# A change to a kernel

A Trainium2 kernel in raw Bass. Each change is traced through the code before it is run; then its result is given, and at the end why.

## The inputs

From the reference program:

~~~python
kernel_name = 'mk_gnn_resnorm_d4_gnn_r32_83a416'
~~~

The reference program's inputs, by name, type and shape:

~~~text
x: float32 [50000, 128]
src: int32 [50000]
dst: int32 [50000]
edge_attr_64: float32 [50000, 64]
edge_type_100: int32 [50000]
L0_gnn_W: float32 [128, 256]
L0_gnn_b: float32 [128]
L1_gnn_W_edge: float32 [192, 128]
L1_gnn_b_edge: float32 [128]
L1_gnn_W_mlp: float32 [256, 128]
L1_gnn_b_mlp: float32 [128]
L2_gnn_basis_weights: float32 [4, 128, 128]
L2_gnn_coefficients: float32 [100, 4]
L2_gnn_loop_weight: float32 [128, 128]
L3_gnn_W: float32 [128, 128]
L3_gnn_att_src: float32 [4, 32]
L3_gnn_att_dst: float32 [4, 32]
L3_gnn_bias: float32 [128]
L3_gnn_bn_gamma: float32 [128]
L3_gnn_bn_beta: float32 [128]
L3_gnn_ln_gamma: float32 [128]
L3_gnn_ln_beta: float32 [128]
L3_gnn_res_W: float32 [128, 128]
L3_gnn_res_b: float32 [128]
L3_gnn_bnres_gamma: float32 [128]
L3_gnn_bnres_beta: float32 [128]
~~~

## The kernel

This version passes the check below. Parts that the changes do not touch are left out, as marked.

~~~python
import concourse.bass as bass
from concourse import mybir
from contextlib import ExitStack
N = 50000
F = 128
P = 128
K = 4
CH = P * K
NCH = -(-N // CH)
NP = NCH * CH
LAST = N - (NCH - 1) * CH
LO = 512
HI = NP // LO
# ... lines 14 to 17 left out
NBASE = 4
EF = 64
SLOTS = 8
# ... lines 21 to 29 left out
def run_chunks(eng, *stages):
    most = max(lag for _, lag in stages)
    head = 1 + -(-most // SLOTS)
    whole = NCH // SLOTS
    def steps(ts):
        for t in ts:
            for work, lag in stages:
                c = t - lag
                if 0 <= c < NCH:
                    work(c, c // SLOTS, c % SLOTS)
    steps(range(head * SLOTS))
    with eng.Fori(head, whole) as i:
        for v in range(SLOTS):
            for work, lag in stages:
                q = i + (v - lag) // SLOTS
                work(i * SLOTS + (v - lag), q, (v - lag) % SLOTS)
    steps(range(whole * SLOTS, NCH + most))
def reused(c, n):
    return not (isinstance(c, int) and c < n)
class Room:
# ... lines 50 to 52 left out
    def sb(self, name, shape, dt=fp32):
        return self.ctx.enter_context(self.nc.sbuf_tensor(f"{self.tag}_{name}", shape, dt))
    def ps(self, name, shape=(P, 512)):
        return self.ctx.enter_context(self.nc.psum_tensor(f"{self.tag}_ps_{name}", list(shape), fp32))
    def sem(self, name):
        self.used.append(self.nc.alloc_semaphore(f"{self.tag}_{name}"))
        return self.used[-1]
# ... lines 60 to 75 left out
def prepare(nc, D, S):
    with ExitStack() as ctx:
# ... lines 78 to 93 left out
        s_store = r.sem("store")
# ... lines 95 to 113 left out
        def _(dve):
# ... lines 115 to 117 left out
            dve.tensor_scalar(gate[:, :], keep[:, :], -1.0, BIG, ALU.add, ALU.mult).then_inc(s_keep, 1)
# ... lines 119 to 129 left out
        def _(pool):
# ... lines 131 to 134 left out
            pool.memset(S["ones"][:, :], 1.0).then_inc(s_id, 1)
            pool.memset(S["eps"][:, :], EPS).then_inc(s_id, 1)
            pool.memset(S["ident"][:, :], 0.0).then_inc(s_id, 1)
            pool.wait_ge(s_id, 5)
            pool.affine_select(out=S["ident"][:, :], in_=S["ident"][:, :], compare_op=ALU.not_equal, fill=1.0,
                               base=0, pattern=[[-1, P]], channel_multiplier=1).then_inc(s_id, 1)
            pool.affine_select(out=S["head"][:, :], in_=S["ones"][:, 0:H], compare_op=ALU.is_ge, fill=0.0,
                               base=0, pattern=[[-HC, H]], channel_multiplier=1).then_inc(s_id, 1)
            pool.affine_select(out=S["head_first"][:, :], in_=S["ones"][:, 0:H], compare_op=ALU.is_equal, fill=0.0,
# ... lines 144 to 147 left out
            pool.affine_select(out=S["before"][:, :], in_=S["ones"][:, 0:P], compare_op=ALU.is_gt, fill=0.0,
                               base=0, pattern=[[1, P]], channel_multiplier=-1).then_inc(s_id, 1)
def edge_sum_rows(nc, D, S):
    with ExitStack() as ctx:
# ... lines 152 to 165 left out
        deg = r.sb("deg", [HI, LO])
        ps_src = [r.ps(f"src{i}") for i in range(2)]
        ps_out = [r.ps(f"out{i}") for i in range(2)]
        ps_count = r.ps("count")
        ps_off = r.ps("off")
# ... lines 171 to 173 left out
        s_store = r.sems("store")
        s_turned = r.sem("turned")
        s_scan = r.sem("scan")
        s_back = r.sem("back")
# ... lines 178 to 182 left out
        s_deg = r.sem("deg")
# ... lines 184 to 186 left out
        def _(sp):
            def load_idx(c, q, u):
# ... lines 189 to 197 left out
            def store(c, q, u):
# ... lines 199 to 201 left out
            run_chunks(sp, (load_idx, 0), (load_keep, 1), (store, 5))
# ... lines 203 to 206 left out
            sp.dma_start(D["deg"].rearrange("(h l) -> h l", l=LO), deg[:, :]).then_inc(s_idx[0], 16)
# ... lines 208 to 217 left out
        def _(pe):
            def turn(c, q, u):
# ... lines 220 to 223 left out
                for k in range(K):
                    ins = pe.transpose(bank[:, k, :], src[:, u, k * F:(k + 1) * F], S["ident"][:, :])
# ... lines 226 to 234 left out
            def back(c, q, u):
                pe.wait_ge(s_scan, c + 1)
                if reused(c, 2):
                    pe.wait_ge(s_out, c - 1)
                cols = run[:, u, :].rearrange("f (p k) -> f k p", k=K)
                for k in range(K):
                    ins = pe.transpose(ps_out[u % 2][:, k * F:(k + 1) * F], cols[:, k, :], S["ident"][:, :])
                ins.then_inc(s_back, 1)
            run_chunks(pe, (turn, 0), (tally, 1), (back, 1))
# ... lines 244 to 246 left out
        def _(dve):
# ... lines 248 to 255 left out
            def scan(c, q, u):
                dve.wait_ge(s_turned, c + 1)
                dve.wait_ge(s_keep[u], 16 * (q + 1))
                if reused(c, SLOTS):
                    dve.wait_ge(s_back, c - SLOTS + 1)
# ... lines 261 to 264 left out
                dve.tensor_tensor_scan(run[:, u, :], keep[:, u, :], ps_src[u % 2][:, :], carry, ALU.mult, ALU.add).then_inc(s_scan, 1)
# ... lines 266 to 269 left out
            dve.tensor_tensor_scan(cum[:, :], S["ones"][0:HI, :], count[:, :], 0.0, ALU.mult, ALU.add).then_inc(s_cnt, 1)
            dve.tensor_scalar(deg[:, :], count[:, :], 1.0, None, ALU.max).then_inc(s_deg, 1)
# ... lines 272 to 275 left out
            dve.tensor_scalar(last[:, :], cum[:, :], before_me[:, 0:1], -1.0 - NP, ALU.add, ALU.add).then_inc(s_cnt, 1)
            dve.wait_ge(s_cnt, 5)
            dve.tensor_tensor(cum[:, :], last[:, :], has[:, :], ALU.mult).then_inc(s_cnt, 1)
            dve.wait_ge(s_cnt, 6)
            dve.tensor_scalar(index[:, :], cum[:, :], float(NP), None, ALU.add).then_inc(s_deg, 1)
        @block.scalar
        def _(act):
            def leave(c, q, u):
                act.wait_ge(s_back, c + 1)
# ... lines 285 to 290 left out
        ins = dve.bn_stats(stats[:, k * 6:(k + 1) * 6], x[:, k * F:(k + 1) * F])
# ... lines 292 to 295 left out
        ins = dve.bn_aggr(mv[:, k, :], stats[:, k * 6:(k + 1) * 6])
    return ins
def row_affine(act, out, x, scale, shift):
    for k in range(K):
        ins = act.activation(out[:, k * F:(k + 1) * F], x[:, k * F:(k + 1) * F], ACT.Identity,
                             bias=shift[:, k:k + 1], scale=scale[:, k:k + 1])
    return ins
def node_mean(nc, D, S):
    with ExitStack() as ctx:
# ... lines 305 to 311 stand in the diff
        mean = r.sb("mean", [P, 2, CH])
        x = r.sb("x", [P, SLOTS, CH])
        xT = r.sb("xT", [P, 2, CH])
        mT = r.sb("mT", [P, 2, CH])
        junk = r.sb("junk", [P, CH])
        ss = r.sb("ss", [P, SLOTS, K])
        nrm = r.sb("nrm", [P, SLOTS, K])
        rn = r.sb("rn", [P, SLOTS, K])
        y = r.sb("y", [P, SLOTS, CH])
        stats = r.sb("stats", [P, SLOTS, K * 6])
        mv = r.sb("mv", [P, SLOTS, K, 2])
        sd = r.sb("sd", [P, SLOTS, K])
# ... lines 324 to 333 stand in the diff
        s_idx = r.sems("idx")
        s_x = r.sems("x")
        s_deg = r.sems("deg")
        s_agg = r.sems("agg")
        s_store = r.sems("store")
        s_rd = r.sem("rd")
        s_mean = r.sem("mean")
# ... lines 341 to 346 stand in the diff
        s_y = r.sem("y")
        s_st = r.sem("st")
        s_mv = r.sem("mv")
        s_sd = r.sem("sd")
# ... lines 351 to 356 left out
        def _(sp):
            def load_idx(c, q, u):
# ... lines 359 to 362 left out
            def load_x(c, q, u):
                if reused(c, SLOTS):
                    sp.wait_ge(s_y, c - SLOTS + 1)
                sp.nop(nofuse=True)
                sp.dma_start(x[:, u, :], rows(D["x0"], c)).then_inc(s_x[u], 16)
                if reused(c, SLOTS):
                    sp.wait_ge(s_rd, c - SLOTS + 1)
                sp.nop(nofuse=True)
                sp.dma_start(deg[:, u, :], vec(D["deg"], c)).then_inc(s_deg[u], 16)
            def store(c, q, u):
# ... lines 373 to 379 stand in the diff
        def _(pool):
            def fetch(c, q, u):
                pool.wait_ge(s_idx[u], 16 * (q + 1))
                if reused(c, SLOTS):
# ... lines 384 to 387 left out
        def _(pe):
            pe.wait_ge(s_w, 32)
            for h in range(2):
                ins = pe.transpose(ps_x[0][:, h * F:(h + 1) * F], w[:, h * F:(h + 1) * F], S["ident"][:, :])
            ins.then_inc(s_wps, 1)
            def turn(c, q, u):
# ... lines 394 to 398 left out
                for k in range(K):
                    pe.transpose(ps_x[u % 2][:, k * P:(k + 1) * P], x[:, u, k * F:(k + 1) * F], S["ident"][:, :])
                pe.wait_ge(s_mean, c + 1)
                for k in range(K):
                    ins = pe.transpose(ps_m[u % 2][:, k * P:(k + 1) * P], mean[:, u % 2, k * F:(k + 1) * F], S["ident"][:, :])
                ins.then_inc(s_turned, 1)
# ... lines 405 to 422 stand in the diff
                act.wait_ge(s_turned, c + 1)
                if reused(c, 2):
                    act.wait_ge(s_mm, c - 1)
# ... lines 426 to 434 stand in the diff
                act.activation(nrm[:, u, :], ss[:, u, :], ACT.Sqrt).then_inc(s_nrm, 1)
            def deviation(c, q, u):
                act.wait_ge(s_mv, c + 1)
                act.activation(sd[:, u, :], mv[:, u, :, 1], ACT.Sqrt, bias=S["eps"][:, 0:1]).then_inc(s_sd, 1)
            def normalise(c, q, u):
                act.wait_ge(s_shift, c + 1)
# ... lines 441 to 454 stand in the diff
            def scale(c, q, u):
                dve.wait_ge(s_rd, c + 1)
                dve.wait_ge(s_agg[u], 16 * K * (q + 1))
                if reused(c, 2):
# ... lines 459 to 465 stand in the diff
                dve.reciprocal(rn[:, u, :], nrm[:, u, :]).then_inc(s_rn, 1)
            def inverse(c, q, u):
                dve.wait_ge(s_sd, c + 1)
                dve.reciprocal(rs[:, u, :], sd[:, u, :]).then_inc(s_rs, 1)
            def residual(c, q, u):
                dve.wait_ge(s_rn, 2 * c + 2)
                if reused(c, SLOTS):
# ... lines 473 to 479 stand in the diff
                dve.scalar_tensor_tensor(shift[:, u, :], mv[:, u, :, 0], -1.0, rs[:, u, :], ALU.mult, ALU.mult).then_inc(s_shift, 1)
            def statistics(c, q, u):
                dve.wait_ge(s_y, c + 1)
                row_stats(dve, y[:, u, :], stats[:, u, :]).then_inc(s_st, 1)
# ... lines 484 to 491 stand in the diff
        wd = r.sb("wd", [P, F])
        we = r.sb("we", [EF, F])
        b = r.sb("b", [P, 1])
# ... lines 495 to 506 left out
        hid = r.sb("hid", [P, 2, CH])
# ... lines 508 to 510 left out
        ps_d = [r.ps(f"d{i}") for i in range(2)]
        ps_f = [r.ps(f"f{i}") for i in range(2)]
        ps_h = [r.ps(f"h{i}") for i in range(2)]
        ps_o = r.ps("o")
        ps_c = r.ps("c")
        s_w = r.sem("w")
# ... lines 517 to 520 left out
        s_store = r.sems("store")
# ... lines 522 to 529 left out
        s_mm = r.sem("mm")
        s_hid = r.sem("hid")
        s_ef = r.sem("ef")
        s_scan = r.sem("scan")
        s_back = r.sem("back")
# ... lines 535 to 538 left out
        def _(sp):
            def load_idx(c, q, u):
# ... lines 541 to 558 left out
            def store(c, q, u):
# ... lines 560 to 566 left out
            run_chunks(sp, (load_idx, 0), (load_rest, 1), (store_coef, 4), (store, 5))
# ... lines 568 to 580 left out
        def _(dve):
# ... lines 582 to 586 left out
            def scan(c, q, u):
                dve.wait_ge(s_hid, c + 1)
                dve.tensor_tensor(ef[:, u % 2, :], dT[:, u, :], hid[:, u % 2, :], ALU.add).then_inc(s_ef, 1)
                dve.wait_ge(s_ef, c + 1)
                dve.wait_ge(s_gate[u], 16 * (q + 1))
                if reused(c, SLOTS):
                    dve.wait_ge(s_back, c - SLOTS + 1)
# ... lines 594 to 597 left out
                dve.tensor_tensor_scan(run[:, u, :], gate[:, u, :], ef[:, u % 2, :], carry, ALU.add, ALU.max).then_inc(s_scan, 1)
# ... lines 599 to 605 left out
        def _(pe):
            pe.wait_ge(s_w, 64)
            def turn(c, q, u):
# ... lines 609 to 613 left out
                for k in range(K):
                    pe.transpose(bank[:, k, :], diff[:, u % 2, k * F:(k + 1) * F], S["ident"][:, :])
                bank = ps_f[u % 2][0:EF, :].rearrange("f (p k) -> f k p", k=K)
                for k in range(K):
                    ins = pe.transpose(bank[:, k, :], feat[:, u, k * EF:(k + 1) * EF], S["ident"][:, :])
                ins.then_inc(s_turned, 1)
            def multiply(c, q, u):
                pe.wait_ge(s_T, c + 1)
                if reused(c, 2):
                    pe.wait_ge(s_hid, c - 1)
                pe.matmul(ps_h[u % 2][:, :], wd[:, :], dT[:, u, :], start=True, stop=False)
                pe.matmul(ps_h[u % 2][:, :], we[:, :], fT[:, u % 2, :], start=False, stop=True).then_inc(s_mm, 1)
            def back(c, q, u):
                pe.wait_ge(s_scan, c + 1)
                if reused(c, 1):
                    pe.wait_ge(s_out, c)
                cols = run[:, u, :].rearrange("f (p k) -> f k p", k=K)
                for k in range(K):
                    ins = pe.transpose(ps_o[:, k * F:(k + 1) * F], cols[:, k, :], S["ident"][:, :])
                ins.then_inc(s_back, 1)
# ... lines 634 to 641 left out
            run_chunks(pe, (turn, 0), (multiply, 1), (back, 2), (coefficients, 2))
        @block.scalar
        def _(act):
            act.dma_start(wd[:, :], D["L1_gnn_W_edge"][0:F, :]).then_inc(s_w, 16)
            act.dma_start(we[:, :], D["L1_gnn_W_edge"][F:F + EF, :]).then_inc(s_w, 16)
            act.dma_start(b[:, :], D["L1_gnn_b_edge"].unsqueeze(1)).then_inc(s_w, 16)
            act.dma_start(coef[:, :], D["L2_gnn_coefficients"]).then_inc(s_w, 16)
            act.wait_ge(s_w, 64)
            def copy(c, q, u):
# ... lines 651 to 653 left out
                if reused(c, 2):
                    act.wait_ge(s_mm, c - 1)
                act.activation(fT[:, u % 2, :], ps_f[u % 2][0:EF, :], ACT.Copy)
                act.activation(dT[:, u, :], ps_d[u % 2][:, :], ACT.Copy).then_inc(s_T, 1)
            def hidden(c, q, u):
                act.wait_ge(s_mm, c + 1)
                if reused(c, 2):
                    act.wait_ge(s_ef, c - 1)
                act.activation(hid[:, u % 2, :], ps_h[u % 2][:, :], ACT.Relu, bias=b[:, 0:1]).then_inc(s_hid, 1)
            def leave(c, q, u):
                act.wait_ge(s_back, c + 1)
                if reused(c, SLOTS):
                    act.wait_ge(s_store[u], 16 * q)
                act.activation(out[:, u, :], ps_o[:, :], ACT.Copy).then_inc(s_out, 1)
# ... lines 668 to 670 left out
                    act.wait_ge(s_coef_store[u], 16 * q)
                act.activation(edge_coef[:, u, :], ps_c[:, 0:K * NBASE], ACT.Copy).then_inc(s_coef_out, 1)
            run_chunks(act, (copy, 0), (hidden, 1), (leave, 2), (leave_coef, 2))
def node_mlp(nc, D, S):
# ... lines 675 to 681 stand in the diff
        xT = r.sb("xT", [P, 2, CH])
        mT = r.sb("mT", [P, 2, CH])
        hid = r.sb("hid", [P, 2, CH])
        y = r.sb("y", [P, SLOTS, CH])
        stats = r.sb("stats", [P, SLOTS, K * 6])
        mv = r.sb("mv", [P, SLOTS, K, 2])
        sd = r.sb("sd", [P, SLOTS, K])
        rs = r.sb("rs", [P, SLOTS, K])
        out = r.sb("out", [P, SLOTS, CH])
# ... lines 691 to 696 stand in the diff
        s_agg = r.sems("agg")
        s_store = r.sems("store")
        s_turned = r.sem("turned")
# ... lines 700 to 705 stand in the diff
        s_sd = r.sem("sd")
        s_rs = r.sem("rs")
        s_out = r.sem("out")
        ctx.callback(r.close)
        block = ctx.enter_context(nc.Block())
        @block.sync
        def _(sp):
            def load_idx(c, q, u):
# ... lines 714 to 717 left out
            def load_x(c, q, u):
                if reused(c, SLOTS):
                    sp.wait_ge(s_y, c - SLOTS + 1)
                sp.nop(nofuse=True)
                sp.dma_start(x[:, u, :], rows(D["x1"], c)).then_inc(s_x[u], 16)
            def store(c, q, u):
# ... lines 724 to 730 stand in the diff
        def _(pool):
            def fetch(c, q, u):
                pool.wait_ge(s_idx[u], 16 * (q + 1))
                if reused(c, SLOTS):
# ... lines 735 to 738 left out
        def _(pe):
            pe.wait_ge(s_w, 48)
            def turn(c, q, u):
# ... lines 742 to 744 left out
                for k in range(K):
                    pe.transpose(ps_x[u % 2][:, k * P:(k + 1) * P], x[:, u, k * F:(k + 1) * F], S["ident"][:, :])
                pe.wait_ge(s_agg[u], 16 * K * (q + 1))
                for k in range(K):
                    ins = pe.transpose(ps_m[u % 2][:, k * P:(k + 1) * P], agg[:, u, k * F:(k + 1) * F], S["ident"][:, :])
                ins.then_inc(s_turned, 1)
            def multiply(c, q, u):
# ... lines 752 to 769 stand in the diff
                    act.wait_ge(s_mm, c - 1)
# ... lines 771 to 790 stand in the diff
            def moments(c, q, u):
                dve.wait_ge(s_st, c + 1)
                row_moments(dve, stats[:, u, :], mv[:, u, :, :]).then_inc(s_mv, 1)
            def inverse(c, q, u):
                dve.wait_ge(s_sd, c + 1)
                dve.reciprocal(rs[:, u, :], sd[:, u, :]).then_inc(s_rs, 1)
            def normalise(c, q, u):
                dve.wait_ge(s_rs, c + 1)
                if reused(c, SLOTS):
                    dve.wait_ge(s_store[u], 16 * q)
                for k in range(K):
# ... lines 802 to 808 stand in the diff
        basis = r.sb("basis", [P, NBASE * F])
        idx = r.sb("idx", [P, SLOTS, K], i32)
        keep = r.sb("keep", [P, SLOTS, CH], bf16)
        coef = r.sb("coef", [P, SLOTS, K * NBASE])
        src = r.sb("src", [P, SLOTS, CH])
        xT = r.sb("xT", [P, 2, CH])
# ... lines 815 to 818 left out
        ps_x = r.ps("x")
        ps_y = [r.ps(f"y{k}") for k in range(K)]
        ps_m = [r.ps(f"m{i}") for i in range(2)]
        ps_o = r.ps("o")
        s_w = r.sem("w")
# ... lines 824 to 827 left out
        s_store = r.sems("store")
        s_turned = r.sem("turned")
        s_T = r.sem("T")
        s_mm = r.sem("mm")
# ... lines 832 to 834 left out
        s_mT = r.sem("mT")
        s_scan = r.sem("scan")
        s_back = r.sem("back")
# ... lines 838 to 841 left out
        def _(sp):
            def load_idx(c, q, u):
# ... lines 844 to 856 left out
            def store(c, q, u):
# ... lines 858 to 860 left out
            run_chunks(sp, (load_idx, 0), (load_rest, 1), (store, 7))
# ... lines 862 to 872 left out
        def _(pe):
            pe.wait_ge(s_w, 16 * NBASE)
            def turn(c, q, u):
# ... lines 876 to 878 left out
                for k in range(K):
                    ins = pe.transpose(ps_x[:, k * P:(k + 1) * P], src[:, u, k * F:(k + 1) * F], S["ident"][:, :])
                ins.then_inc(s_turned, 1)
            def multiply(c, q, u):
                pe.wait_ge(s_T, c + 1)
                for k in range(K):
                    if reused(c, 1):
                        pe.wait_ge(s_msg, K * (c - 1) + k + 1)
                    pe.matmul(ps_y[k][:, :], xT[:, u % 2, k * P:(k + 1) * P], basis[:, :], start=True, stop=True).then_inc(s_mm, 1)
            def turn_message(c, q, u):
# ... lines 889 to 892 left out
                for k in range(K):
                    ins = pe.transpose(bank[:, k, :], msg[:, u % 2, k * F:(k + 1) * F], S["ident"][:, :])
                ins.then_inc(s_mT, 1)
            def back(c, q, u):
                pe.wait_ge(s_scan, c + 1)
                if reused(c, 1):
                    pe.wait_ge(s_out, c)
                cols = run[:, u, :].rearrange("f (p k) -> f k p", k=K)
                for k in range(K):
                    ins = pe.transpose(ps_o[:, k * F:(k + 1) * F], cols[:, k, :], S["ident"][:, :])
                ins.then_inc(s_back, 1)
            run_chunks(pe, (turn, 0), (multiply, 1), (turn_message, 2), (back, 4))
        @block.scalar
        def _(act):
            for b in range(NBASE):
                act.dma_start(basis[:, b * F:(b + 1) * F], D["L2_gnn_basis_weights"][b, :, :]).then_inc(s_w, 16)
            def copy(c, q, u):
                act.wait_ge(s_turned, c + 1)
                if reused(c, 2):
                    act.wait_ge(s_mm, K * (c - 1))
                act.activation(xT[:, u % 2, :], ps_x[:, :], ACT.Copy).then_inc(s_T, 1)
            def first(c, q, u):
                act.wait_ge(s_coef[u], 16 * (q + 1))
                for k in range(K):
                    act.wait_ge(s_mm, K * c + k + 1)
                    if reused(c, 1):
                        act.wait_ge(s_part, 2 * K * (c - 1) + 2 * (k // 2) * 2 + k % 2 + 1)
                    act.activation(part[:, 0, k * F:(k + 1) * F], ps_y[k][:, 0:F], ACT.Copy,
                                   scale=coef[:, u, k * NBASE:k * NBASE + 1]).then_inc(s_first, 1)
            def leave(c, q, u):
                act.wait_ge(s_back, c + 1)
                if reused(c, SLOTS):
                    act.wait_ge(s_store[u], 16 * q)
                act.activation(out[:, u, :], ps_o[:, :], ACT.Copy).then_inc(s_out, 1)
            run_chunks(act, (copy, 0), (first, 1), (leave, 4))
        @block.vector
        def _(dve):
            def combine(c, q, u):
                for pair in range(K // 2):
                    for b in range(1, NBASE):
                        for k in (2 * pair, 2 * pair + 1):
# ... lines 934 to 941 left out
                            ins = dve.scalar_tensor_tensor(into, ps_y[k][:, b * F:(b + 1) * F],
                                                           coef[:, u, k * NBASE + b:k * NBASE + b + 1],
                                                           part[:, b - 1, f], ALU.mult, ALU.add)
                            ins.then_inc(s_msg if b == NBASE - 1 else s_part, 1)
            def scan(c, q, u):
                dve.wait_ge(s_mT, c + 1)
                dve.wait_ge(s_keep[u], 16 * (q + 1))
                if reused(c, SLOTS):
                    dve.wait_ge(s_back, c - SLOTS + 1)
# ... lines 951 to 954 left out
                dve.tensor_tensor_scan(run[:, u, :], keep[:, u, :], ps_m[u % 2][:, :], carry, ALU.mult, ALU.add).then_inc(s_scan, 1)
            run_chunks(dve, (combine, 1), (scan, 3))
def node_relations(nc, D, S):
    with ExitStack() as ctx:
# ... lines 959 to 966 left out
        deg = r.sb("deg", [P, SLOTS, K])
        sdeg = r.sb("sdeg", [P, SLOTS, K])
        rdeg = r.sb("rdeg", [P, SLOTS, K])
        agg = r.sb("agg", [P, SLOTS, CH])
        x = r.sb("x", [P, SLOTS, CH])
        xT = r.sb("xT", [P, 2, CH])
# ... lines 973 to 983 left out
        ps_o = [r.ps(f"o{i}") for i in range(2)]
# ... lines 985 to 987 left out
        s_w = r.sem("w")
# ... lines 989 to 995 left out
        s_deg = r.sems("deg")
        s_agg = r.sems("agg")
        s_store = r.sems("store")
        s_tab_store = r.sems("tab_store")
        s_sdeg = r.sem("sdeg")
        s_rdeg = r.sem("rdeg")
        s_turned = r.sem("turned")
        s_T = r.sem("T")
        s_mm = r.sem("mm")
        s_pre = r.sem("pre")
        s_y = r.sem("y")
# ... lines 1007 to 1021 left out
        def _(sp):
            def load_idx(c, q, u):
# ... lines 1024 to 1027 left out
            def load_x(c, q, u):
                if reused(c, SLOTS):
                    sp.wait_ge(s_y, c - SLOTS + 1)
# ... lines 1031 to 1035 left out
                sp.dma_start(deg[:, u, :], vec(D["deg"], c)).then_inc(s_deg[u], 16)
            def store(c, q, u):
# ... lines 1038 to 1059 left out
        def _(pe):
            pe.wait_ge(s_w, 80)
            pe.transpose(ps_h[0][:, 0:P], w[:, :], S["ident"][:, :]).then_inc(s_wps, 1)
# ... lines 1063 to 1065 left out
            def turn(c, q, u):
# ... lines 1067 to 1072 left out
            def multiply(c, q, u):
# ... lines 1074 to 1079 left out
                ins.then_inc(s_mm, 1)
# ... lines 1081 to 1105 left out
        def _(act):
            act.dma_start(loop[:, :], D["L2_gnn_loop_weight"]).then_inc(s_w, 16)
            act.dma_start(w[:, :], D["L3_gnn_W"]).then_inc(s_w, 16)
            act.dma_start(S["res_w"][:, :], D["L3_gnn_res_W"]).then_inc(s_w, 16)
            act.dma_start(att[:, 0:1], D["L3_gnn_att_src"].rearrange("h c -> (h c)").unsqueeze(1)).then_inc(s_w, 16)
            act.dma_start(att[:, 1:2], D["L3_gnn_att_dst"].rearrange("h c -> (h c)").unsqueeze(1)).then_inc(s_w, 16)
            act.wait_ge(s_wps, 1)
            act.activation(wT[:, :], ps_h[0][:, 0:P], ACT.Copy).then_inc(s_wT, 1)
            act.wait_ge(s_w, 80)
# ... lines 1115 to 1117 left out
            def root(c, q, u):
# ... lines 1119 to 1121 left out
                act.activation(sdeg[:, u, :], deg[:, u, :], ACT.Sqrt).then_inc(s_sdeg, 1)
            def copy(c, q, u):
                act.wait_ge(s_turned, c + 1)
                if reused(c, 2):
                    act.wait_ge(s_mm, c - 1)
                act.activation(xT[:, u % 2, :], ps_x[:, :], ACT.Copy).then_inc(s_T, 1)
            def deviation(c, q, u):
                act.wait_ge(s_mv, c + 1)
                act.activation(sd[:, u, :], mv[:, u, :, 1], ACT.Sqrt, bias=S["eps"][:, 0:1]).then_inc(s_sd, 1)
# ... lines 1131 to 1143 left out
            def normalise(c, q, u):
# ... lines 1145 to 1151 left out
        def _(dve):
            dve.wait_ge(s_w, 80)
            for j in range(2):
                dve.tensor_scalar(heads[:, j * H:(j + 1) * H], S["head"][:, :], att[:, j:j + 1], None, ALU.mult).then_inc(s_heads, 1)
            def invert(c, q, u):
# ... lines 1157 to 1159 left out
                dve.reciprocal(rdeg[:, u, :], sdeg[:, u, :]).then_inc(s_rdeg, 1)
            def residual(c, q, u):
                dve.wait_ge(s_mm, c + 1)
# ... lines 1163 to 1168 left out
            def inverse(c, q, u):
                dve.wait_ge(s_sd, c + 1)
                dve.reciprocal(rs[:, u, :], sd[:, u, :]).then_inc(s_rs, 1)
            def relu_add(c, q, u):
# ... lines 1173 to 1175 left out
                dve.scalar_tensor_tensor(y[:, u, :], pre[:, u % 2, :], 0.0, x[:, u, :], ALU.max, ALU.add).then_inc(s_y, 1)
            def shifts(c, q, u):
                dve.wait_ge(s_rs, c + 1)
                dve.scalar_tensor_tensor(shift[:, u, :], mv[:, u, :, 0], -1.0, rs[:, u, :], ALU.mult, ALU.mult).then_inc(s_shift, 1)
            def row_statistics(c, q, u):
                dve.wait_ge(s_y, c + 1)
                row_stats(dve, y[:, u, :], stats[:, u, :]).then_inc(s_st, 1)
            def moments(c, q, u):
                dve.wait_ge(s_st, c + 1)
                row_moments(dve, stats[:, u, :], mv[:, u, :, :]).then_inc(s_mv, 1)
            def statistics(c, q, u):
# ... lines 1187 to 1194 left out
def edge_attention(nc, D, S):
    with ExitStack() as ctx:
# ... lines 1197 to 1214 left out
        ps_o = [r.ps(f"o{i}") for i in range(2)]
# ... lines 1216 to 1219 left out
        s_store = r.sems("store")
# ... lines 1221 to 1231 left out
        s_back = r.sem("back")
# ... lines 1233 to 1236 left out
        def _(sp):
            def load_idx(c, q, u):
# ... lines 1239 to 1248 left out
            def store(c, q, u):
# ... lines 1250 to 1266 left out
        def _(dve):
            dve.memset(top[:, 0, 0:1], -BIG).then_inc(s_first, 1)
            def logits(c, q, u):
# ... lines 1270 to 1272 left out
                dve.tensor_tensor(lin[:, u % 2, :, :], a_src, a_dst, ALU.add).then_inc(s_lin, 1)
                dve.wait_ge(s_lin, c + 1)
                dve.scalar_tensor_tensor(logit[:, u % 2, :, :], lin[:, u % 2, :, :], 0.2, lin[:, u % 2, :, :], ALU.mult, ALU.max).then_inc(s_logit, 1)
            def maximum(c, q, u):
                dve.wait_ge(s_turned, c + 1)
                dve.wait_ge(s_gate[u], 16 * (q + 1))
                if reused(c, 1):
                    if reused(c, SLOTS):
                        dve.wait_ge(s_back, c - SLOTS + 1)
# ... lines 1282 to 1284 left out
                dve.tensor_tensor_scan(top[:, u, 1:CH + 1], gate[:, u, :], ps_a[u % 2][:, :], top[:, u, 0:1], ALU.add, ALU.max).then_inc(s_top, 1)
# ... lines 1286 to 1288 left out
                dve.tensor_tensor(moved[:, u % 2, :], top[:, u, 0:CH], gate[:, u, :], ALU.add).then_inc(s_moved, 1)
# ... lines 1290 to 1292 left out
            def sums(c, q, u):
                dve.wait_ge(s_exp, c + 1)
                dve.tensor_tensor(wrow[:, u % 2, :], grow[:, u % 2, 1, :], ps_h[u % 2][:, :], ALU.mult).then_inc(s_wrow, 1)
                if reused(c, SLOTS):
                    dve.wait_ge(s_back, c - SLOTS + 1)
# ... lines 1298 to 1302 left out
                dve.tensor_tensor_scan(den[:, u, :], decay[:, u % 2, 1, :], grow[:, u % 2, 1, :], first, ALU.mult, ALU.add).then_inc(s_scan, 1)
                dve.wait_ge(s_wrow, c + 1)
                dve.tensor_tensor_scan(num[:, u, :], decay[:, u % 2, 1, :], wrow[:, u % 2, :], second, ALU.mult, ALU.add).then_inc(s_scan, 1)
            run_chunks(dve, (logits, 0), (maximum, 1), (sums, 2))
        @block.tensor
        def _(pe):
            def turn(c, q, u):
# ... lines 1310 to 1320 left out
            def back(c, q, u):
                pe.wait_ge(s_scan, 2 * (c + 1))
                if reused(c, 2):
                    pe.wait_ge(s_out, c - 1)
                cols = num[:, u, :].rearrange("f (p k) -> f k p", k=K)
                for k in range(K):
                    pe.transpose(ps_o[u % 2][:, k * F:(k + 1) * F], cols[:, k, :], S["ident"][:, :])
                cols = [t.rearrange("f (p k) -> f k p", k=K) for t in (den[:, u, :], top[:, u, 1:CH + 1])]
                for k in range(K):
                    for j in range(2):
                        at = (2 * k + j) * H
                        ins = pe.matmul(ps_d[u % 2][:, at:at + H], cols[j][:, k, :], S["head_first"][:, :], start=True, stop=True)
                ins.then_inc(s_back, 1)
            run_chunks(pe, (turn, 0), (back, 3))
        @block.scalar
        def _(act):
            def widen(c, q, u):
# ... lines 1338 to 1341 left out
                act.activation(wide[:, u % 2, :, :].rearrange("p k (h c) -> p (k h) c", h=H),
                               flat.unsqueeze(2).to_broadcast([P, K * H, HC]), ACT.Copy).then_inc(s_wide, 1)
# ... lines 1344 to 1349 left out
            def leave(c, q, u):
                act.wait_ge(s_back, c + 1)
# ... lines 1352 to 1358 left out
def node_attention(nc, D, S):
    with ExitStack() as ctx:
        r = Room(nc, ctx, "n3")
        bias = r.sb("bias", [P, 1])
# ... lines 1363 to 1371 left out
        s_bias = r.sem("bias")
# ... lines 1373 to 1375 left out
        s_store = r.sems("store")
# ... lines 1377 to 1382 left out
        s_mm = r.sem("mm")
# ... lines 1384 to 1388 left out
        def _(sp):
            def load_idx(c, q, u):
# ... lines 1391 to 1399 left out
            def store(c, q, u):
# ... lines 1401 to 1415 left out
        def _(dve):
# ... lines 1417 to 1420 left out
            def exponents(c, q, u):
# ... lines 1422 to 1424 left out
                dve.tensor_tensor(four("lin", v), cut(own, u, F, F + H), cut(own, u, F + H, W3), ALU.add).then_inc(s_step, 1)
                dve.wait_ge(s_step, 3 * c + 1)
                dve.scalar_tensor_tensor(four("logit", v), four("lin", v), 0.2, four("lin", v), ALU.mult, ALU.max).then_inc(s_step, 1)
# ... lines 1428 to 1433 left out
            def weigh(c, q, u):
# ... lines 1435 to 1437 left out
                dve.tensor_tensor(four("den", v), cut(agg, u, F, F + H), pair[:, 0, :, :], ALU.mult).then_inc(s_fold, 1)
                dve.wait_ge(s_fold, 3 * c + 1)
                dve.tensor_tensor(four("den", v), four("den", v), pair[:, 1, :, :], ALU.add).then_inc(s_fold, 1)
                dve.wait_ge(s_fold, 3 * c + 2)
                dve.reciprocal(four("rden", v), four("den", v)).then_inc(s_fold, 1)
# ... lines 1443 to 1448 left out
                if reused(c, 2):
                    dve.wait_ge(s_mm, c - 1)
# ... lines 1451 to 1455 left out
            def statistics(c, q, u):
# ... lines 1457 to 1463 left out
        def _(act):
            act.dma_start(bias[:, :], D["L3_gnn_bias"].unsqueeze(1)).then_inc(s_bias, 16)
# ... lines 1466 to 1469 left out
            def leave(c, q, u):
                act.wait_ge(s_mm, c + 1)
# ... lines 1472 to 1474 left out
                act.activation(out[:, u, :], ps_t[u % 2][:, :], ACT.Identity, bias=bias[:, 0:1]).then_inc(s_out, 1)
# ... lines 1476 to 1478 left out
        def _(pe):
            def add(c, q, u):
# ... lines 1481 to 1487 left out
                ins.then_inc(s_mm, 1)
            run_chunks(pe, (add, 1))
def finish(nc, D, S):
    with ExitStack() as ctx:
# ... lines 1492 to 1512 left out
        xT = r.sb("xT", [P, 2, CH])
# ... lines 1514 to 1533 left out
        s_store = r.sems("store")
# ... lines 1535 to 1545 left out
        s_mm = r.sem("mm")
        s_sum = r.sem("sum")
        s_relu = r.sem("relu")
        s_y = r.sem("y")
# ... lines 1550 to 1554 left out
        def _(sp):
            for j, name in enumerate(("bn_gamma", "bn_beta", "ln_gamma", "ln_beta", "res_b", "bnres_gamma", "bnres_beta")):
                sp.dma_start(cols[:, j:j + 1], D[f"L3_gnn_{name}"].unsqueeze(1)).then_inc(s_cols, 16)
# ... lines 1558 to 1562 left out
            def load_x(c, q, u):
# ... lines 1564 to 1567 left out
            def store(c, q, u):
# ... lines 1569 to 1576 left out
        def _(pool):
# ... lines 1578 to 1583 left out
            def residual(c, q, u):
# ... lines 1585 to 1622 left out
                dve.tensor_scalar(diag[:, j, :], S["ident"][:, :], vecs[:, 2 + j:3 + j], None, ALU.mult).then_inc(s_diag, 1)
# ... lines 1624 to 1670 left out
        def _(act):
            act.wait_ge(s_aggr, 1)
            act.activation(dev[:, :], mvs[:, :, 1], ACT.Sqrt, bias=S["eps"][:, 0:1]).then_inc(s_dev, 1)
            def deviation(i):
# ... lines 1675 to 1684 left out
            def copy(c, q, u):
# ... lines 1686 to 1689 left out
            def normalise(c, q, u):
# ... lines 1691 to 1701 left out
        def _(pe):
# ... lines 1703 to 1717 left out
            def turn(c, q, u):
# ... lines 1719 to 1724 left out
            def multiply(c, q, u):
# ... lines 1726 to 1742 left out
        S = {"iota": r.sb("iota", [P, LO], fp16), "iota_p": r.sb("iota_p", [P, 1]), "ones": r.sb("ones", [P, LO]),
             "eps": r.sb("eps", [P, 1]), "ident": r.sb("ident", [P, P]), "before": r.sb("before", [P, P]),
             "hi": r.sb("hi", [P, NP // P]), "lo": r.sb("lo", [P, NP // P]),
             "head": r.sb("head", [P, H]), "head_first": r.sb("head_first", [P, H]),
             "res_w": r.sb("res_w", [P, F]),
             "res_stats": r.sb("res_stats", [P, 6 * NCH]), "gat_stats": r.sb("gat_stats", [P, 6 * NCH])}
# ... lines 1749 to 1778 left out
    D = {n: nc.dram_tensor(f"in_{n}", a.shape, mybir.dt.from_np(a.dtype), kind="ExternalInput").ap()
         for n, a in arrays.items()}
    D["x4"] = nc.dram_tensor("out_x4", (NP, F), fp32, kind="ExternalOutput").ap()
    for name, shape, dt in SCRATCH:
        D[name] = nc.dram_tensor(f"tmp_{name}", shape, dt, kind="Internal").ap()
# ... lines 1784 to 1786 left out
~~~

## The check

Each version is built for the chip and then run in the instruction-level simulator with its race detector on. The run must end, and the outputs must be finite and agree with the reference within bounds. A version can fail by a data race, a semaphore race, a deadlock, NaN or inf, wrong values, a read of memory that it has not written, or a refusal by the build. The simulator fills memory that was never written with NaN and refuses most reads of bytes that still belong to an earlier tile.

## Change 1, to the kernel above

~~~diff
--- before.py
+++ after.py
@@ -305,7 +305,8 @@
         r = Room(nc, ctx, "n0")
         w = r.sb("w", [P, 2 * F])
         wt = r.sb("wt", [P, 2 * F])
-        b = r.sb("b", [1, F])
+        b = r.sb("b", [P, 1])
+        hid = r.sb("hid", [P, 2, CH])
         idx = r.sb("idx", [P, SLOTS, K], i32)
         deg = r.sb("deg", [P, SLOTS, K])
         agg = r.sb("agg", [P, SLOTS, CH])
@@ -324,10 +325,11 @@
         rs = r.sb("rs", [P, SLOTS, K])
         shift = r.sb("shift", [P, SLOTS, K])
         out = r.sb("out", [P, SLOTS, CH])
-        ps_rdeg = r.ps("rdeg")
+        rdeg = r.sb("rdeg", [P, SLOTS * K])
         ps_x = [r.ps(f"x{i}") for i in range(2)]
         ps_m = [r.ps(f"m{i}") for i in range(2)]
         ps_o = [r.ps(f"o{i}") for i in range(2)]
+        ps_b = [r.ps(f"b{i}") for i in range(2)]
         s_w = r.sem("w")
         s_wps = r.sem("wps")
         s_wt = r.sem("wt")
@@ -341,6 +343,8 @@
         s_turned = r.sem("turned")
         s_T = r.sem("T")
         s_mm = r.sem("mm")
+        s_hid = r.sem("hid")
+        s_back = r.sem("back")
         s_sq = r.sem("sq")
         s_nrm = r.sem("nrm")
         s_rn = r.sem("rn")
@@ -373,7 +377,7 @@
                 sp.wait_ge(s_out, c + 1)
                 sp.nop(nofuse=True)
                 sp.dma_start(rows(D["x1"], c), out[:, u, :]).then_inc(s_store[u], 16)
-            run_chunks(sp, (load_idx, 0), (load_x, 0), (store, 9))
+            run_chunks(sp, (load_idx, 0), (load_x, 0), (store, 10))
             for u in range(SLOTS):
                 sp.wait_ge(s_store[u], 16 * len(range(u, NCH, SLOTS)))
         @block.gpsimd
@@ -405,18 +409,21 @@
             def multiply(c, q, u):
                 pe.wait_ge(s_T, c + 1)
                 if reused(c, 2):
+                    pe.wait_ge(s_hid, c - 1)
+                pe.matmul(ps_o[u % 2][:, :], wt[:, 0:F], xT[:, u % 2, :], start=True, stop=False)
+                pe.matmul(ps_o[u % 2][:, :], wt[:, F:2 * F], mT[:, u % 2, :], start=False, stop=True).then_inc(s_mm, 1)
+            def back(c, q, u):
+                pe.wait_ge(s_hid, c + 1)
+                if reused(c, 2):
                     pe.wait_ge(s_y, c - 1)
                 for k in range(K):
-                    o = ps_o[u % 2][:, k * F:(k + 1) * F]
-                    pe.matmul(o, xT[:, u % 2, k * P:(k + 1) * P], wt[:, 0:F], start=True, stop=False)
-                    pe.matmul(o, mT[:, u % 2, k * P:(k + 1) * P], wt[:, F:2 * F], start=False, stop=False)
-                    ins = pe.matmul(o, S["ones"][0:1, 0:P], b[0:1, :], start=False, stop=True)
-                ins.then_inc(s_mm, 1)
-            run_chunks(pe, (turn, 0), (multiply, 1))
+                    ins = pe.transpose(ps_b[u % 2][:, k * F:(k + 1) * F], hid[:, u % 2, k * P:(k + 1) * P], S["ident"][:, :])
+                ins.then_inc(s_back, 1)
+            run_chunks(pe, (turn, 0), (back, 2), (multiply, 1))
         @block.scalar
         def _(act):
             act.dma_start(w[:, :], D["L0_gnn_W"]).then_inc(s_w, 16)
-            act.dma_start(b[:, :], D["L0_gnn_b"].unsqueeze(0)).then_inc(s_w, 16)
+            act.dma_start(b[:, :], D["L0_gnn_b"].unsqueeze(1)).then_inc(s_w, 16)
             act.wait_ge(s_wps, 1)
             act.activation(wt[:, :], ps_x[0][:, 0:2 * F], ACT.Copy).then_inc(s_wt, 1)
             def copy(c, q, u):
@@ -426,9 +433,9 @@
                 act.activation(xT[:, u % 2, :], ps_x[u % 2][:, :], ACT.Copy)
                 act.activation(mT[:, u % 2, :], ps_m[u % 2][:, :], ACT.Copy).then_inc(s_T, 1)
             def squares(c, q, u):
-                act.wait_ge(s_mm, c + 1)
-                for k in range(K):
-                    ins = act.activation(junk[:, k * F:(k + 1) * F], ps_o[u % 2][:, k * F:(k + 1) * F], ACT.Square,
+                act.wait_ge(s_back, c + 1)
+                for k in range(K):
+                    ins = act.activation(junk[:, k * F:(k + 1) * F], ps_b[u % 2][:, k * F:(k + 1) * F], ACT.Square,
                                          accum_out=ss[:, u, k:k + 1])
                 ins.then_inc(s_sq, 1)
                 act.wait_ge(s_sq, c + 1)
@@ -441,14 +448,21 @@
                 if reused(c, SLOTS):
                     act.wait_ge(s_store[u], 16 * q)
                 row_affine(act, out[:, u, :], y[:, u, :], rs[:, u, :], shift[:, u, :]).then_inc(s_out, 1)
-            run_chunks(act, (deviation, 4), (copy, 0), (squares, 1), (normalise, 5))
+            run_chunks(act, (deviation, 5), (copy, 0), (squares, 2), (normalise, 6))
         @block.vector
         def _(dve):
             def invert(c, q, u):
                 dve.wait_ge(s_deg[u], 16 * (q + 1))
                 if reused(c, SLOTS):
                     dve.wait_ge(s_mean, c - SLOTS + 1)
-                dve.reciprocal(ps_rdeg[:, u * K:(u + 1) * K], deg[:, u, :]).then_inc(s_rd, 1)
+                dve.reciprocal(rdeg[:, u * K:(u + 1) * K], deg[:, u, :]).then_inc(s_rd, 1)
+            def shifted(c, q, u):
+                if not reused(c, 1):
+                    dve.wait_ge(s_w, 32)
+                dve.wait_ge(s_mm, c + 1)
+                if reused(c, 2):
+                    dve.wait_ge(s_back, c - 1)
+                dve.tensor_scalar(hid[:, u % 2, :], ps_o[u % 2][:, :], b[:, 0:1], None, ALU.add).then_inc(s_hid, 1)
             def clamp(c, q, u):
                 dve.wait_ge(s_nrm, c + 1)
                 dve.tensor_scalar(nrm[:, u, :], nrm[:, u, :], 1e-12, None, ALU.max).then_inc(s_rn, 1)
@@ -459,7 +473,7 @@
                     dve.wait_ge(s_turned, c - 1)
                 dve.tensor_tensor(mean[:, u % 2, :].rearrange("p (k f) -> p k f", k=K),
                                   agg[:, u, :].rearrange("p (k f) -> p k f", k=K),
-                                  ps_rdeg[:, u * K:(u + 1) * K].unsqueeze(2).to_broadcast([P, K, F]),
+                                  rdeg[:, u * K:(u + 1) * K].unsqueeze(2).to_broadcast([P, K, F]),
                                   ALU.mult).then_inc(s_mean, 1)
             def norm_inverse(c, q, u):
                 dve.wait_ge(s_rn, 2 * c + 1)
@@ -473,7 +487,7 @@
                     dve.wait_ge(s_out, c - SLOTS + 1)
                 for k in range(K):
                     f = slice(k * F, (k + 1) * F)
-                    ins = dve.scalar_tensor_tensor(y[:, u, f], ps_o[u % 2][:, f], rn[:, u, k:k + 1], x[:, u, f], ALU.mult, ALU.add)
+                    ins = dve.scalar_tensor_tensor(y[:, u, f], ps_b[u % 2][:, f], rn[:, u, k:k + 1], x[:, u, f], ALU.mult, ALU.add)
                 ins.then_inc(s_y, 1)
             def shifts(c, q, u):
                 dve.wait_ge(s_rs, c + 1)
@@ -484,8 +498,8 @@
             def moments(c, q, u):
                 dve.wait_ge(s_st, c + 1)
                 row_moments(dve, stats[:, u, :], mv[:, u, :, :]).then_inc(s_mv, 1)
-            run_chunks(dve, (invert, 0), (inverse, 5), (scale, 0), (shifts, 5), (clamp, 2), (statistics, 3),
-                       (norm_inverse, 2), (moments, 3), (residual, 2))
+            run_chunks(dve, (invert, 0), (inverse, 6), (scale, 0), (shifts, 6), (clamp, 3), (statistics, 4),
+                       (norm_inverse, 3), (moments, 4), (residual, 3), (shifted, 1))
 def edge_max(nc, D, S):
     with ExitStack() as ctx:
         r = Room(nc, ctx, "e1")
@@ -675,7 +689,7 @@
     with ExitStack() as ctx:
         r = Room(nc, ctx, "n1")
         w = r.sb("w", [P, 2 * F])
-        b = r.sb("b", [1, F])
+        b = r.sb("b", [P, 1])
         idx = r.sb("idx", [P, SLOTS, K], i32)
         agg = r.sb("agg", [P, SLOTS, CH])
         x = r.sb("x", [P, SLOTS, CH])
@@ -691,6 +705,7 @@
         ps_x = [r.ps(f"x{i}") for i in range(2)]
         ps_m = [r.ps(f"m{i}") for i in range(2)]
         ps_o = [r.ps(f"o{i}") for i in range(2)]
+        ps_b = [r.ps(f"b{i}") for i in range(2)]
         s_w = r.sem("w")
         s_idx = r.sems("idx")
         s_x = r.sems("x")
@@ -700,6 +715,7 @@
         s_T = r.sem("T")
         s_mm = r.sem("mm")
         s_hid = r.sem("hid")
+        s_back = r.sem("back")
         s_y = r.sem("y")
         s_st = r.sem("st")
         s_mv = r.sem("mv")
@@ -724,7 +740,7 @@
                 sp.wait_ge(s_out, c + 1)
                 sp.nop(nofuse=True)
                 sp.dma_start(rows(D["x2"], c), out[:, u, :]).then_inc(s_store[u], 16)
-            run_chunks(sp, (load_idx, 0), (load_x, 0), (store, 7))
+            run_chunks(sp, (load_idx, 0), (load_x, 0), (store, 8))
             for u in range(SLOTS):
                 sp.wait_ge(s_store[u], 16 * len(range(u, NCH, SLOTS)))
         @block.gpsimd
@@ -752,18 +768,21 @@
                 pe.wait_ge(s_T, c + 1)
                 if reused(c, 2):
                     pe.wait_ge(s_hid, c - 1)
-                for k in range(K):
-                    o = ps_o[u % 2][:, k * F:(k + 1) * F]
-                    pe.matmul(o, xT[:, u % 2, k * P:(k + 1) * P], w[:, 0:F], start=True, stop=False)
-                    pe.matmul(o, mT[:, u % 2, k * P:(k + 1) * P], w[:, F:2 * F], start=False, stop=False)
-                    ins = pe.matmul(o, S["ones"][0:1, 0:P], b[0:1, :], start=False, stop=True)
-                ins.then_inc(s_mm, 1)
-            run_chunks(pe, (turn, 0), (multiply, 1))
+                pe.matmul(ps_o[u % 2][:, :], w[:, 0:F], xT[:, u % 2, :], start=True, stop=False)
+                pe.matmul(ps_o[u % 2][:, :], w[:, F:2 * F], mT[:, u % 2, :], start=False, stop=True).then_inc(s_mm, 1)
+            def back(c, q, u):
+                pe.wait_ge(s_hid, c + 1)
+                if reused(c, 2):
+                    pe.wait_ge(s_y, c - 1)
+                for k in range(K):
+                    ins = pe.transpose(ps_b[u % 2][:, k * F:(k + 1) * F], hid[:, u % 2, k * P:(k + 1) * P], S["ident"][:, :])
+                ins.then_inc(s_back, 1)
+            run_chunks(pe, (turn, 0), (back, 2), (multiply, 1))
         @block.scalar
         def _(act):
             for h in range(2):
                 act.dma_start(w[:, h * F:(h + 1) * F], D["L1_gnn_W_mlp"][h * F:(h + 1) * F, :]).then_inc(s_w, 16)
-            act.dma_start(b[:, :], D["L1_gnn_b_mlp"].unsqueeze(0)).then_inc(s_w, 16)
+            act.dma_start(b[:, :], D["L1_gnn_b_mlp"].unsqueeze(1)).then_inc(s_w, 16)
             def copy(c, q, u):
                 act.wait_ge(s_turned, c + 1)
                 if reused(c, 2):
@@ -771,20 +790,22 @@
                 act.activation(xT[:, u % 2, :], ps_x[u % 2][:, :], ACT.Copy)
                 act.activation(mT[:, u % 2, :], ps_m[u % 2][:, :], ACT.Copy).then_inc(s_T, 1)
             def hidden(c, q, u):
+                if not reused(c, 1):
+                    act.wait_ge(s_w, 48)
                 act.wait_ge(s_mm, c + 1)
                 if reused(c, 2):
-                    act.wait_ge(s_y, c - 1)
-                act.activation(hid[:, u % 2, :], ps_o[u % 2][:, :], ACT.Relu).then_inc(s_hid, 1)
+                    act.wait_ge(s_back, c - 1)
+                act.activation(hid[:, u % 2, :], ps_o[u % 2][:, :], ACT.Relu, bias=b[:, 0:1]).then_inc(s_hid, 1)
             def deviation(c, q, u):
                 act.wait_ge(s_mv, c + 1)
                 act.activation(sd[:, u, :], mv[:, u, :, 1], ACT.Sqrt, bias=S["eps"][:, 0:1]).then_inc(s_sd, 1)
-            run_chunks(act, (deviation, 3), (copy, 0), (hidden, 1))
+            run_chunks(act, (deviation, 4), (copy, 0), (hidden, 1))
         @block.vector
         def _(dve):
             def residual(c, q, u):
-                dve.wait_ge(s_hid, c + 1)
+                dve.wait_ge(s_back, c + 1)
                 dve.wait_ge(s_x[u], 16 * (q + 1))
-                dve.scalar_tensor_tensor(y[:, u, :], x[:, u, :], 2.0, hid[:, u % 2, :], ALU.mult, ALU.add).then_inc(s_y, 1)
+                dve.scalar_tensor_tensor(y[:, u, :], x[:, u, :], 2.0, ps_b[u % 2][:, :], ALU.mult, ALU.add).then_inc(s_y, 1)
             def statistics(c, q, u):
                 dve.wait_ge(s_y, c + 1)
                 row_stats(dve, y[:, u, :], stats[:, u, :]).then_inc(s_st, 1)
@@ -802,7 +823,7 @@
                     f = slice(k * F, (k + 1) * F)
                     ins = dve.tensor_scalar(out[:, u, f], y[:, u, f], mv[:, u, k, 0:1], rs[:, u, k:k + 1], ALU.subtract, ALU.mult)
                 ins.then_inc(s_out, 1)
-            run_chunks(dve, (residual, 2), (inverse, 3), (statistics, 2), (normalise, 3), (moments, 2))
+            run_chunks(dve, (residual, 3), (inverse, 4), (statistics, 3), (normalise, 4), (moments, 3))
 def edge_relations(nc, D, S):
     with ExitStack() as ctx:
         r = Room(nc, ctx, "e2")
~~~

### Trace

1. The diff, in order.
 - `node_mean` buffers: `b` becomes `[P, 1]`, `hid` `[P, 2, CH]` is new, and `rdeg` moves from PSUM to SBUF as `[P, 32]`. `ps_b` adds two banks.
 - Semaphores `s_hid` and `s_back` are new.
 - SP: store lag goes 9 → 10.
 - PE: `multiply` writes a whole bank with weights stationary. A new `back` transposes `hid` into `ps_b`. The stage order is turn 0, back 2, multiply 1.
 - ACT: `b` is loaded as a column. `squares` waits on `s_back` and reads `ps_b`. Lags are 5, 0, 2, 6.
 - DVE: `invert` and `scale` use SBUF `rdeg`. `shifted` is new. `residual` reads `ps_b`. The lags from clamp onward rise by one, and shifted 1 comes last.
 - `node_mlp`: the same shape of change. `hidden` takes the bias and `residual` reads `ps_b`. Store lag is 8; the DVE lags are 3, 4, 3, 4, 3.

2. Space. PSUM in `node_mean`: x 2, m 2, o 2, b 2 = 8 banks, with the old rdeg bank gone. `node_mlp`: 2+2+2+2 = 8. `edge_max` already holds 2+2+2+1+1 = 8, so eight fit and no other room holds one. SBUF grows by 4 KiB for `hid`; the printed large buffers (x, y, out, agg at 16 KiB each, plus the pairs) come to about 80 KiB, far below the limit. Semaphores grow by two and one.

3. Does the new matmul keep the meaning? Before, `xT` chunk [in, 128 nodes] was stationary and `wt` [in, out] moving, giving [nodes, out]. Now lhsT = `wt[:, 0:F]` [in, out] and rhs = `xT[:, u % 2, :]` [in, 512], giving [out, 512 nodes]. That is 512 fp32, exactly one bank. The pair is start=True/stop=False, then start=False/stop=True, adjacent on PE and alone in the bank. Bias is indexed by out, hence by partition: `b[:, 0:1]` from `unsqueeze(1)`, [128, 1]. Transposing `hid[:, u % 2, k*P:(k+1)*P]` puts node on partition and out on column, at `k*F`, the old layout. The values are the same up to rounding. In `node_mlp`, `w[:, h*F:...]` holds rows of `W_mlp`, [in, out], so the same holds; Relu commutes with the transpose, and the bias precedes it as before.

4. Is `b` landed before it is read? `node_mean`: two DMAs raise `s_w` to 32, and `shifted(0)` has `dve.wait_ge(s_w, 32)`. `not reused(c, 1)` is true only for the int 0, and later chunks follow on the same queue. `node_mlp`: three DMAs give 48, with `act.wait_ge(s_w, 48)` in `hidden(0)`. Only the full count is awaited in each case. Closed.

5. `node_mean` reuse of two-deep buffers, c = 5 (slot 1).
 - `ps_o[1]`: `multiply(5)` waits `s_hid >= 4`, so `shifted(3)` has read it. `shifted(5)` waits `s_mm >= 6`.
 - `hid[1]`: `shifted(5)` waits `s_back >= 4`, so `back(3)` has finished; `back(5)` waits `s_hid >= 6`.
 - `ps_b[1]`: `back(5)` waits `s_y >= 4`, so `residual(3)` is done. Did ACT's `squares(3)` also finish? `residual(3)` waits `s_rn >= 8`, after clamp(3), which waits `s_nrm >= 4`, raised by the Sqrt after `s_sq`. Yes.
 - `xT`/`mT`: `copy(5)` waits `s_mm >= 4`, raised by the last matmul of chunk 3; the Trainium skill (TensorE) says matmuls complete in program order, so the first one is covered too.
 At c = 0 and 1 the reuse waits are skipped and nothing preceded them in those slots.

6. Can ACT and DVE meet in one bank? The Trainium skill (PSUM) counts even two reads of one bank and quadrant as a collision. `squares(c)` and `residual(c)` both read `ps_b[c % 2]`, but the `s_nrm`/`s_rn` chain orders them. `squares(c+1)` is in the other bank; `squares(c+2)` needs `back(c+2)`, which needs `residual(c)`. `ps_o` is read only by DVE. No meeting.

7. `rdeg` in SBUF: `invert(c)` waits `s_mean >= c-7`, so `scale(c-8)` has read slot u, and `scale` waits `s_rd >= c+1`. The tensor_tensor now has two SBUF inputs, both starting at partition 0, so the quadrant hang condition does not arise.

8. Eight-slot buffers with longer lags. `nrm`/`ss`: `squares(c)` needs `back(c)`, which needs `residual(c-2)`, after `norm_inverse(c-8)`. `y`: `residual` waits `s_out >= c-7`. `rs` and `shift`: that wait covers `normalise(c-8)`, and `inverse(c)` comes later on DVE. `mv`: `moments(c)` at DVE step c+4 follows `inverse(c-8)`, which waited `s_sd`, and `shifts(c-8)`, both at step c-2, and its own wait on `s_st`, raised by the later `statistics(c)`, covers both. `out`: `normalise` waits `s_store[u] >= 16*q`. `x`: `load_x` waits `s_y >= c-7`, the last reader. All hold.

9. Deadlock in `node_mean`, step t.
 - PE: turn(t), back(t-2), multiply(t-1). `back(t-2)` needs `shifted(t-2)` and `residual(t-4)`, both DVE step t-1. `multiply(t-1)` needs `copy(t-1)`, ACT step t-1, and `shifted(t-3)`.
 - DVE: `scale(t)` needs turn(t-2). clamp(t-3) needs `squares(t-3)`, ACT t-1, which needs `back(t-3)`, PE t-1, which needs `shifted(t-3)`, DVE t-2. `inverse(t-6)` needs `deviation(t-6)`, ACT t-1, needing `moments(t-6)`, DVE t-2. `shifted(t-1)`, last, needs `multiply(t-1)`, PE t, and `back(t-3)`.
 - ACT: `deviation(t-5)` needs `moments(t-5)`, DVE t-1. `copy(t)` needs turn(t), which needs `scale(t)`; `scale(t)` stands ahead of everything that waits on ACT step t. `squares(t-2)` needs PE step t. `normalise(t-6)` needs shifts(t-6), DVE t, early, whose waits reach ACT t-1.
 - SP: `store(t-10)` needs ACT t-4, while `normalise(c)` needs `store(c-8)`, SP step c+2, against ACT step c+6.
 Every edge points back or to an earlier stage of the same step. No cycle.

10. `run_chunks` with the new lags: NCH = 98, whole = 12. Lag 10: head = 3, first loop chunk 24-10 = 14. Lag 8: head = 2, first chunk 8, q = 2 + (-8)//8 = 1, slot 0, matching chunk 8. Lag 6: head = 2, first chunk 10, above every reuse threshold of 8. Tails run to 98+most, so chunk 97 passes every stage.

11. `node_mlp`. `multiply` keeps `s_hid >= c-1`, so ACT has read `ps_o`. `hidden(c)` waits `s_back >= c-1`, `back(c)` waits `s_hid >= c+1` and `s_y >= c-1`, and `residual` waits `s_back >= c+1`. It takes one PSUM and one SBUF input, legal on DVE. Order: `back(t-2)` needs ACT t-1 and DVE t-1; `residual(t-3)` needs PE t-1; `deviation(t-4)` needs `moments(t-4)`, DVE t-1; `inverse(t-4)` needs ACT t, whose deviation is first. `store(t-8)` needs `normalise(t-8)`, DVE t-4, and `normalise(c)` at step c+4 needs SP step c. Acyclic. `y` is rewritten by DVE itself and read only on DVE; before `residual(c)`, `statistics(c-1)` waits `s_y >= c`, raised by `residual(c-1)`, which covers the reads of chunk c-8; relative lags are unchanged.

12. Left out: lines 394–398 and 742–744 (the waits at the head of `turn`). The change does not alter the buffers those govern.

13. Forecast: no fault was found. The riskiest new access is `back` writing `ps_b`, which ACT and DVE both read; `pe.wait_ge(s_y, c - 1)` closes it through the norm chain. The version should pass.

Verdict before the run: it passes the check (chance of passing: 91 in 100).

### Result

The version passed the check. It also gave the right result on a Trainium2 chip.

## Why change 1 passed

A near version deadlocked:

~~~text
DeadlockException: Deadlock detected!
simulate(): machine quiescent with 24 timeline(s) still parked — deadlock:
  Core 0: PE waits for DVE, DVE waits for PE.
  The program has branches, so an instruction said to be still to come may never run.
  Core 0: PE is stuck at I-2777 (Matmult, kernel.py:407): n0_mean (Sem144) is 1 and must be >= 2. DVE I-3881 (TensorTensor, kernel.py:474) would add 1, but comes 2 instruc
~~~

From that version to this one:

~~~diff
--- before.py
+++ after.py
@@ -499,6 +499,6 @@
                 dve.wait_ge(s_st, c + 1)
                 row_moments(dve, stats[:, u, :], mv[:, u, :, :]).then_inc(s_mv, 1)
-            run_chunks(dve, (invert, 0), (shifted, 1), (inverse, 6), (scale, 0), (shifts, 6), (clamp, 3), (statistics, 4),
-                       (norm_inverse, 3), (moments, 4), (residual, 3))
+            run_chunks(dve, (invert, 0), (inverse, 6), (scale, 0), (shifts, 6), (clamp, 3), (statistics, 4),
+                       (norm_inverse, 3), (moments, 4), (residual, 3), (shifted, 1))
 def edge_max(nc, D, S):
     with ExitStack() as ctx:
~~~

The order of stages on DVE was the place most likely to break. In one step t, PE runs `turn(t)`, `back(t-2)`, `multiply(t-1)`, and `turn(t)` contains `pe.wait_ge(s_mean, c + 1)`, which only `scale(t)` satisfies. `shifted(t-1)` contains `dve.wait_ge(s_mm, c + 1)`, raised by `multiply(t-1)`, which PE reaches only after `turn(t)`. So on DVE `scale(t)` must come before `shifted(t-1)`. The passing list has `(scale, 0)` third and `(shifted, 1)` last.

The near version put `(shifted, 1)` directly after `(invert, 0)`. At t = 1, `shifted(0)` wants `s_mm` at 1. `multiply(0)` is queued behind `turn(1)`, `turn(1)` wants `s_mean` at 2, and `scale(1)` is queued behind `shifted(0)`. The message shows this: PE is stuck at I-2777 with `n0_mean` 1 where 2 is needed, and DVE I-3881, the `TensorTensor` of `scale`, is still to come. The printed part does not name DVE's own wait; it is likely the one on `s_mm`.

The deciding rule comes from the code: each engine's stages are issued in the listed order, so a stage that waits on another engine must not stand ahead of the stage which that engine needs first.

The trace in hindsight. Step 9 decided it: it set `scale(t)` ahead and noted "`shifted(t-1)`, last, needs `multiply(t-1)`, PE t", the edge that the near version turned into a cycle. Recounting agrees: eight PSUM banks, first loop chunks 14, 8 and 10 for lags 10, 8 and 6, and `store(c-8)` at SP step c+2 against `normalise(c)` at ACT step c+6. Step 12 rested on left-out lines, the waits at the head of `turn`. The pass settles that doubt for the check, and the chip run gave the right result.

To carry over. When a change adds a stage that waits on another engine to a `run_chunks` list, walk one step of both queues: whatever the other engine must receive before it can signal has to be issued ahead of the new wait.
